# A change to a kernel

A Trainium2 kernel in Tile for eight cores. Each change is traced through the code before it is run; then its result is given, and at the end why.

## The inputs

From the reference program:

~~~python
kernel_name = 'mk_prb_d1_jaxref_r8_150ec5'
~~~

The reference program's inputs, by name, type and shape, before any split over the cores:

~~~text
L0_attn_X: bfloat16 [32, 256, 128]
L0_attn_Wq: bfloat16 [128, 128]
L0_attn_Wk: bfloat16 [128, 128]
L0_attn_Wv: bfloat16 [128, 128]
L0_attn_Wo: bfloat16 [128, 128]
L0_attn_We: bfloat16 [16, 128]
L0_ffn_gate_w: bfloat16 [8, 128]
L0_ffn_w1: bfloat16 [512, 8, 128]
L0_ffn_b1: bfloat16 [8, 512]
L0_ffn_w2: bfloat16 [128, 8, 512]
L0_ffn_b2: bfloat16 [8, 128]
~~~

## The kernel

This version passes the check below.

~~~python
import concourse.bass as bass
import concourse.tile as tile
from concourse import mybir
from concourse.libnrt import ArmIdentity
from concourse.kernels.custom_comms.operand import get_peer_info
BF = mybir.dt.bfloat16
F32 = mybir.dt.float32
U32 = mybir.dt.uint32
ALU = mybir.AluOpType
ACT = mybir.ActivationFunctionType
AX = mybir.AxisListType
ENG = mybir.EngineType
NB, S, D, H, DK, DE = 4, 256, 128, 16, 8, 16
NT = NB * S // 128
E, F = 8, 512
SCALE = 1.0 / (DK ** 0.5)
HT = NT // 2
CAP = 192
NSC = CAP * E // 128
EW = 2 * F
FAR = 1 << 20
PASSES = 3
DEN = (1e-25, 1e30)
NG = 16
PRE = 10
def input_shard_spec():
    ax = ("core_a", "core_b", "hbm")
    return {"L0_attn_X": (ax, None, None), "L0_ffn_w1": (None, ax, None),
            "L0_ffn_w2": (None, ax, None), "L0_ffn_b1": (ax, None)}
def kernel(tc, ins, outs):
    nc = tc.nc
    out = outs[0]
    X = ins["L0_attn_X"]
    phys = {ArmIdentity(i, n=128).logical: ArmIdentity(i, n=128).pa for i in range(128)}
    with (
        tc.sbuf_pool(name="const", bufs=1) as cp,
        tc.sbuf_pool(name="work", bufs=3) as wp,
        tc.sbuf_pool(name="probs", bufs=6) as pp,
        tc.tile_pool(name="dram", bufs=1, space=bass.MemoryType.DRAM) as dp,
        tc.psum_pool(name="ps_s", bufs=3) as ps_s,
        tc.psum_pool(name="ps_m", bufs=1) as ps_m,
    ):
        wall = cp.tile([128, E, EW], BF, name="wall")
        every = cp.tile([128, 8, NB, 2 * D], BF, name="every")
        av_bank = ps_m.tile([128, 2, H, DK + 1], F32, name="av_bank")
        misc = ps_m.tile([128, 512], F32, name="misc")
        def scratch(dt=F32):
            return misc[:] if dt == F32 else misc[:].bitcast(BF)
        def pair_of_banks():
            t = ps_s.tile([128, 2, 512], F32, name="hd", tag="sp")
            return t[:, 0, :], t[:, 1, :]
        with tc.collective(replica_groups=[list(range(8))], shared_outs=[wall[:], every[:]], sems=3) as cc:
          with tc.manual_schedule(engines={ENG.Activation, ENG.PE}):
            x_sb = cp.tile([128, NT, D], BF, name="x_sb")
            Xv = X[:, :, :].rearrange("b (p t) d -> p b (t d)", t=2)
            xb = x_sb[:].rearrange("p (b t) d -> p b (t d)", t=2)
            wnat = cp.tile([128, 4, D], BF, name="wnat")
            wegn = cp.tile([24, D], BF, name="wegn")
            w1n = cp.tile([128, 4, D], BF, name="w1n")
            w2n = cp.tile([128, F], BF, name="w2n")
            mine = cp.tile([128, EW], BF, name="mine")
            b2n = cp.tile([E, D], BF, name="b2n")
            nc.sync.dma_start(out=xb[:, 0:2, :], in_=Xv[:, 0:2, :])
            nc.scalar.dma_start(out=wnat[:, 1, :], in_=ins["L0_attn_Wk"][:, :])
            nc.sync.dma_start(out=wnat[:, 0, :], in_=ins["L0_attn_Wq"][:, :])
            nc.scalar.dma_start(out=wegn[0:16, :], in_=ins["L0_attn_We"][:, :])
            nc.sync.dma_start(out=xb[:, 2:4, :], in_=Xv[:, 2:4, :])
            nc.sync.dma_start(out=wegn[16:24, :], in_=ins["L0_ffn_gate_w"][:, :])
            nc.sync.dma_start(out=w1n[:], in_=ins["L0_ffn_w1"][:, :, :].rearrange("(c p) e d -> p (c e) d", p=128))
            nc.sync.dma_start(out=w2n[:], in_=ins["L0_ffn_w2"][:, :, :].rearrange("d e f -> d (e f)"))
            nc.sync.dma_start(out=mine[127:128, 0:F], in_=ins["L0_ffn_b1"][:, :])
            nc.sync.dma_start(out=wnat[:, 2, :], in_=ins["L0_attn_Wv"][:, :])
            nc.sync.dma_start(out=wnat[:, 3, :], in_=ins["L0_attn_Wo"][:, :])
            nc.sync.dma_start(out=b2n[:], in_=ins["L0_ffn_b2"][:, :])
            epsb = cp.tile([128, 1], F32, name="epsb")
            nc.vector.memset(epsb[:], 1e-5)
            warm = cp.tile([128, 1], F32, name="warm")
            nc.scalar.activation(out=warm[:], in_=epsb[:], func=ACT.Sqrt)
            aq = cp.tile([128, H, 32], BF, name="aq")
            ak = cp.tile([128, H, 32], BF, name="ak")
            nc.vector.memset(aq[:], 0.0)
            nc.vector.memset(ak[:], 0.0)
            zt = cp.tile([128, NSC * D], BF, name="zt")
            nc.vector.memset(zt[:], 0.0)
            G = cp.tile([128, 2, NT, D], BF, name="G")
            nc.vector.memset(G[:], 0.0)
            Xs = [dp.tile([128 * NSC, D], BF, name=f"Xs{h}") for h in range(2)]
            Ys = [dp.tile([128 * NSC, D], BF, name=f"Ys{h}") for h in range(2)]
            for h in range(2):
                nc.sync.dma_start(out=Xs[h][:, :].rearrange("(p s) d -> p (s d)", p=128), in_=zt[:])
            ident = cp.tile([128, 128], BF, name="ident")
            nc.gpsimd.memset(ident[:], 1.0)
            nc.gpsimd.affine_select(out=ident[:], in_=ident[:], pattern=[[-1, 128]], compare_op=ALU.is_equal,
                                    fill=0.0, base=0, channel_multiplier=1)
            ones = cp.tile([128, 128], BF, name="ones")
            nc.gpsimd.memset(ones[:], 1.0)
            iota8 = cp.tile([128, E], F32, name="iota8")
            nc.gpsimd.iota(iota8[:], pattern=[[1, E]], base=0, channel_multiplier=0, allow_small_or_imprecise_dtypes=True)
            su = cp.tile([128, 128], BF, name="su")
            nc.gpsimd.affine_select(out=su[:], in_=ones[:], pattern=[[1, 128]], compare_op=ALU.is_gt,
                                    fill=0.0, base=0, channel_multiplier=-1)
            ce = cp.tile([128, 2, E], F32, name="ce")
            ce4 = ce[:].rearrange("p r (i j) -> p r i j", j=2)
            nc.gpsimd.iota(ce4[:, 0, :, :], pattern=[[3, E // 2], [1, 2]], base=0, channel_multiplier=0, allow_small_or_imprecise_dtypes=True)
            nc.gpsimd.iota(ce4[:, 1, :, :], pattern=[[0, E // 2], [64 * NSC - 1, 2]], base=2 - 128 * NSC, channel_multiplier=0,
                           allow_small_or_imprecise_dtypes=True)
            vaug = cp.tile([128, NT, H, DK + 1], BF, name="vaug")
            nc.gpsimd.memset(vaug[:, :, :, DK:DK + 1], 1.0)
            gT = cp.tile([128, E], BF, name="gT")
            wvT = cp.tile([128, D], BF, name="wvT")
            woT = cp.tile([128, D], BF, name="woT")
            hd = [pair_of_banks() for _ in range(3)]
            tw = scratch(BF)
            nc.tensor.transpose(tw[:, 0:128], wnat[:, 1, :], ident[:])
            nc.tensor.transpose(tw[:, 256:280], wegn[:], ident[0:24, 0:24])
            nc.tensor.transpose(tw[:, 128:256], wnat[:, 0, :], ident[:])
            web = tw[:, 256:256 + DE].unsqueeze(1).to_broadcast([128, H, DE])
            st = cp.tile([128, NT, 6], F32, name="st")
            mv = cp.tile([128, NT, 2], F32, name="mv")
            rstd = cp.tile([128, NT], F32, name="rstd")
            xn = cp.tile([128, NT, D], BF, name="xn")
            xnT = cp.tile([128, NT, 128], BF, name="xnT")
            def emit_st(t0, t1):
                for t in range(t0, t1):
                    nc.vector.bn_stats(out=st[:, t, :], in_=x_sb[:, t, :])
            def emit_ag(t0, t1):
                for t in range(t0, t1):
                    nc.vector.bn_aggr(out=mv[:, t, :], in_=st[:, t, :])
                sl = slice(t0, t1)
                nc.scalar.activation(out=rstd[:, sl], in_=mv[:, sl, 1], func=ACT.Sqrt, bias=epsb[:])
            def emit_norm(t0, t1):
                sl = slice(t0, t1)
                nc.vector.reciprocal(out=rstd[:, sl], in_=rstd[:, sl])
                for t in range(t0, t1):
                    nc.vector.tensor_scalar(out=xn[:, t, :], in0=x_sb[:, t, :], scalar1=mv[:, t, 0:1],
                                            scalar2=rstd[:, t:t + 1], op0=ALU.subtract, op1=ALU.mult)
            def emit_xt(t0, t1, bank):
                tp = bank.bitcast(BF)
                for t in range(t0, t1):
                    nc.tensor.transpose(tp[:, (t - t0) * 128:(t - t0) * 128 + 128], xn[:, t, :], ident[:])
                return lambda: nc.vector.tensor_copy(out=xnT[:, t0:t1, :].rearrange("p t q -> p (t q)"), in_=tp[:, 0:128 * (t1 - t0)])
            qk = cp.tile([128, NG, 2, S], BF, name="qk")
            def emit_qk(n, kbank=None, act=False):
                b, g = divmod(n, 4)
                rhs = xnT[:, 2 * b:2 * b + 2, :].rearrange("p t q -> p (t q)")
                qp = scratch().rearrange("p (i q) -> p i q", i=2)
                kp = qp[:, 0, :] if kbank is None else kbank[:, 0:S]
                for o, w in ((kp, ak), (qp[:, 1, :], aq)):
                    nc.tensor.matmul(o, lhsT=w[:, 4 * g:4 * g + 4, :].rearrange("p h r -> p (h r)"), rhs=rhs, start=True, stop=True)
                if act:
                    return lambda: nc.scalar.copy(out=qk[:, n, :, :], in_=qp)
                if kbank is None:
                    nc.vector.tensor_copy(out=qk[:, n, :, :], in_=qp)
                else:
                    nc.scalar.copy(out=qk[:, n, 0, :], in_=kp)
                    nc.vector.tensor_copy(out=qk[:, n, 1, :], in_=qp[:, 1, :])
            pts = {}
            def emit_s(n):
                sps = [ps_s.tile([128, 2, 2, S], F32, name="sp") for _ in range(2)]
                for kt in range(2):
                    for j in range(4):
                        nc.tensor.matmul(sps[j // 2][:, j % 2, kt, :], lhsT=qk[32 * j:32 * j + 32, n, 0, kt * 128:kt * 128 + 128],
                                         rhs=qk[32 * j:32 * j + 32, n, 1, :], start=True, stop=True)
                for jp in range(2):
                    pt = pp.tile([128, 2, 2, S], BF, name="pt")
                    pts[2 * n + jp] = (pt, sps[jp])
            def emit_exp(u):
                pt, sp = pts[u]
                nc.scalar.activation(out=pt[:], in_=sp[:], func=ACT.Exp, scale=SCALE)
            rc = cp.tile([128, NB, 2, H], F32, name="rc")
            on = cp.tile([128, NB, 2, H, DK], BF, name="on")
            def emit_av(u):
                n, jp = divmod(u, 2)
                b, g = divmod(n, 4)
                pt, _ = pts.pop(u)
                for jj in range(2):
                    h = 4 * g + jp * 2 + jj
                    for qt in range(2):
                        for kt in range(2):
                            nc.tensor.matmul(av_bank[:, qt, h, :], lhsT=pt[:, jj, kt, qt * 128:qt * 128 + 128],
                                             rhs=vaug[:, 2 * b + kt, h, :], start=(kt == 0), stop=(kt == 1))
                if u % 8 == 7:
                    emit_on(b)
            def emit_on(b):
                nc.vector.reciprocal(out=rc[:, b, :, :], in_=av_bank[:, :, :, DK])
                nc.vector.tensor_tensor(out=on[:, b, :, :, :], in0=av_bank[:, :, :, 0:DK],
                                        in1=rc[:, b, :, :].unsqueeze(3).to_broadcast([128, 2, H, DK]), op=ALU.mult)
            acc = cp.tile([128, NT, D], F32, name="acc")
            ot = cp.tile([128, NB, 2 * 128], BF, name="ot")
            def emit_fin1(b):
                ps = scratch(BF)
                for qt in range(2):
                    nc.tensor.transpose(ps[:, qt * 128:qt * 128 + 128], on[:, b, qt, :, :].rearrange("p h r -> p (h r)"), ident[:])
                nc.vector.tensor_copy(out=ot[:, b, :], in_=ps[:, 0:256])
            def emit_fin2(b):
                fin = scratch()[:, 0:256].rearrange("p (t d) -> p t d", d=D)
                for qt in range(2):
                    nc.tensor.matmul(fin[:, qt, :], lhsT=ot[:, b, qt * 128:qt * 128 + 128], rhs=woT[:], start=True, stop=False)
                    nc.tensor.matmul(fin[:, qt, :], lhsT=gateT[:, 2 * b + qt, :], rhs=b2n[:], start=False, stop=True)
                nc.vector.tensor_tensor(out=acc[:, 2 * b:2 * b + 2, :], in0=fin, in1=x_sb[:, 2 * b:2 * b + 2, :], op=ALU.add)
            def emit_v(hf):
                vp = scratch().rearrange("p (t h r) -> p t h r", t=4, h=H)
                for i in range(4):
                    nc.tensor.matmul(vp[:, i, :, :], lhsT=xnT[:, 4 * hf + i, :], rhs=wvT[:], start=True, stop=True)
                nc.vector.tensor_copy(out=vaug[:, 4 * hf:4 * hf + 4, :, 0:DK], in_=vp)
            head = tc.manual_schedule(engines={ENG.DVE})
            head.__enter__()
            emit_st(0, 2)
            emit_ag(0, 2)
            emit_st(2, 4)
            emit_norm(0, 2)
            nc.scalar.copy(out=ak[:, :, 0:DK], in_=tw[:, 0:128].rearrange("p (h r) -> p h r", h=H))
            nc.scalar.copy(out=ak[:, :, DK:DK + DE], in_=web)
            nc.scalar.copy(out=aq[:, :, 0:DK], in_=tw[:, 128:256].rearrange("p (h r) -> p h r", h=H))
            nc.scalar.mul(out=aq[:, :, DK:DK + DE], in_=web, mul=0.1 / SCALE)
            nc.scalar.copy(out=gT[:], in_=tw[:, 256 + DE:256 + DE + E])
            ev = emit_xt(0, 2, hd[0][0])
            emit_st(4, 6)
            ev()
            emit_st(6, 8)
            emit_ag(2, 8)
            emit_qk(0, hd[1][0])
            nc.scalar.activation(out=warm[:], in_=epsb[:], func=ACT.Exp)
            emit_s(0)
            emit_norm(2, 8)
            ev = emit_qk(1, act=True)
            emit_xt(2, 4, hd[2][0])()
            emit_xt(4, 8, hd[2][1])()
            emit_exp(0)
            ev()
            emit_exp(1)
            av_flat = av_bank[:].rearrange("p q h r -> p (q h r)")
            lg_ps = av_flat[:, 0:NT * E].rearrange("p (t e) -> p t e", e=E)
            for t in range(NT):
                nc.tensor.matmul(lg_ps[:, t, :], lhsT=xnT[:, t, :], rhs=gT[:], start=True, stop=True)
            lg = cp.tile([128, NT, E], F32, name="lg")
            nc.vector.tensor_copy(out=lg[:], in_=lg_ps)
            w1d = cp.tile([128, 4, D], BF, name="w1d")
            nc.gpsimd.tensor_tensor(out=w1d[:], in0=w1n[:], in1=w1n[:, :, D - 1:D].to_broadcast([128, 4, D]), op=ALU.subtract)
            def emit_expert_weights():
                t1 = scratch(BF)
                for c in range(4):
                    nc.tensor.transpose(t1[:, c * 128:c * 128 + 128], w1d[:, c, :], ident[:])
                for c in range(4):
                    nc.tensor.transpose(t1[:, F + c * 128:F + c * 128 + 128], w2n[:, c * 128:c * 128 + 128], ident[:])
                nc.vector.tensor_copy(out=mine[0:127, 0:F], in_=t1[0:127, 0:F])
                nc.vector.tensor_copy(out=mine[:, F:EW], in_=t1[:, F:EW])
                cc.remote_dma_broadcast_einops(wall[:], mine[:], remote_sem=cc.sems[0], repeat="R p f -> S p R f")
                cc.wait_inc(cc.sems[0], 16, acquire=[wall[:]])
            def emit_wvo():
                tv = av_flat[:, 64:192].bitcast(BF)
                nc.tensor.transpose(tv[:, 0:128], wnat[:, 2, :], ident[:])
                nc.tensor.transpose(tv[:, 128:256], wnat[:, 3, :], ident[:])
                def ev():
                    nc.vector.tensor_copy(out=wvT[:], in_=tv[:, 0:128])
                    nc.vector.tensor_copy(out=woT[:], in_=tv[:, 128:256])
                return ev
            emit_s(1)
            ev_wvo = emit_wvo()
            ev = emit_qk(2, act=True)
            emit_exp(2)
            ev()
            mx = cp.tile([128, NT, 8], F32, name="mx")
            mi = cp.tile([128, NT, 8], U32, name="mi")
            for t in range(NT):
                nc.vector.max(out=mx[:, t, :], in_=lg[:, t, :])
            for t in range(NT):
                nc.vector.max_index(out=mi[:, t, :], in_max=mx[:, t, :], in_values=lg[:, t, :])
            ev_wvo()
            mif = cp.tile([128, 2, NT], F32, name="mif")
            nc.vector.tensor_copy(out=mif[:].rearrange("p k t -> p t k"), in_=mi[:, :, 0:2])
            oh = cp.tile([128, 2, NT, E], BF, name="oh")
            nc.vector.tensor_tensor(out=oh[:].rearrange("p k t e -> p (k t) e"),
                                    in0=iota8[:].unsqueeze(1).to_broadcast([128, 2 * NT, E]),
                                    in1=mif[:].rearrange("p k t -> p (k t)").unsqueeze(2).to_broadcast([128, 2 * NT, E]), op=ALU.is_equal)
            ms = cp.tile([128, 2, HT, E], BF, name="ms")
            nc.vector.tensor_tensor(out=ms[:].rearrange("p h t e -> p (h t) e"), in0=oh[:, 0, :, :], in1=oh[:, 1, :, :], op=ALU.add)
            emit_v(0)
            ex = cp.tile([128, NT, E], F32, name="ex")
            nc.vector.tensor_tensor(out=ex[:], in0=mx[:], in1=mx[:, :, 0:1].to_broadcast([128, NT, E]), op=ALU.subtract)
            idx = cp.tile([128, 2, NT], U32, name="idx")
            xs = [cp.tile([128, NSC, D], BF, name=f"xs{h}") for h in range(2)]
            rk, q, q1, q2 = (cp.tile([128, NT, E], F32, name=f"rows{i}") for i in range(4))
            qm = cp.tile([128, 2, NT, E], F32, name="qm")
            def emit_rows(r, q, ix):
                bc = [128, NT, E]
                nc.vector.scalar_tensor_tensor(out=q[:], in0=r[:], scalar=float(NSC), in1=ce[:, 0:1, :].to_broadcast(bc), op0=ALU.mult, op1=ALU.add)
                nc.vector.scalar_tensor_tensor(out=q1[:], in0=r[:], scalar=128.0, in1=ce[:, 1:2, :].to_broadcast(bc), op0=ALU.is_ge, op1=ALU.mult)
                nc.vector.tensor_scalar(out=q2[:], in0=r[:], scalar1=float(CAP), scalar2=float(FAR), op0=ALU.is_ge, op1=ALU.mult)
                nc.vector.tensor_tensor(out=q[:], in0=q[:], in1=q1[:], op=ALU.add)
                nc.vector.tensor_tensor(out=q[:], in0=q[:], in1=q2[:], op=ALU.add)
                for k in range(2):
                    nc.vector.tensor_tensor(out=qm[:, k, :, :], in0=oh[:, k, :, :], in1=q[:], op=ALU.mult)
                with nc.allow_low_precision("slot rows are integers, exact in every format used"):
                    nc.vector.tensor_reduce(out=ix[:], in_=qm[:], axis=AX.X, op=ALU.add)
            def emit_scatter(h, ix, dst, xt):
                scs = []
                for t in range(h * HT, h * HT + HT):
                    for k in range(2):
                        i = nc.gpsimd.indirect_dma_start(out=dst[:, :], out_offset=bass.IndirectOffsetOnAxis(ap=ix[:, k, t:t + 1], axis=0),
                                                         in_=xn[:, t, :], in_offset=None, oob_is_err=False)
                        for p in scs:
                            tc.declare_no_dep(i.ins, p.ins, reason="slots of different assignments are different rows")
                        scs.append(i)
                nc.sync.dma_start(out=xt[:].rearrange("p s d -> p (s d)"), in_=dst[:, :].rearrange("(p s) d -> p (s d)", p=128))
            def emit_route():
                pf = av_flat[:, 0:NT * E].rearrange("p (h t e) -> p h t e", h=2, e=E)
                nc.tensor.matmul(pf, lhsT=su[:], rhs=ms[:], start=True, stop=False)
                for tt in range(HT - 1):
                    n = HT - 1 - tt
                    nc.tensor.matmul(pf[:, :, tt + 1:HT, :], lhsT=ones[:], rhs=ms[:, :, tt:tt + 1, :].to_broadcast([128, 2, n, E]),
                                     start=False, stop=(tt == HT - 2))
                nc.vector.tensor_copy(out=rk[:], in_=pf.rearrange("p h t e -> p (h t) e"))
                emit_rows(rk, q, idx)
                nc.vector.memset(xn[:, :, D - 1:D], 1.0)
                for h in range(2):
                    emit_scatter(h, idx, Xs[h], xs[h])
            pr = cp.tile([128, 2, NT], F32, name="pr")
            gateb = cp.tile([128, NT, E], BF, name="gateb")
            gateT = cp.tile([E, NT, 128], BF, name="gateT")
            def emit_probs():
                nc.scalar.activation(out=ex[:], in_=ex[:], func=ACT.Exp)
                sm = cp.tile([128, NT], F32, name="sm")
                nc.vector.tensor_reduce(out=sm[:], in_=ex[:], axis=AX.X, op=ALU.add)
                nc.vector.reciprocal(out=sm[:], in_=sm[:])
                nc.vector.tensor_tensor(out=pr[:], in0=ex[:, :, 0:2].rearrange("p t k -> p k t"),
                                        in1=sm[:].unsqueeze(1).to_broadcast([128, 2, NT]), op=ALU.mult)
                gm = cp.tile([128, 2, NT, E], F32, name="gm")
                nc.vector.tensor_tensor(out=gm[:].rearrange("p k t e -> p (k t) e"), in0=oh[:].rearrange("p k t e -> p (k t) e"),
                                        in1=pr[:].rearrange("p k t -> p (k t)").unsqueeze(2).to_broadcast([128, 2 * NT, E]), op=ALU.mult)
                nc.vector.tensor_tensor(out=gateb[:], in0=gm[:, 0, :, :], in1=gm[:, 1, :, :], op=ALU.add)
            def emit_gatet():
                gt = scratch(BF)
                for t in range(NT):
                    nc.tensor.transpose(gt[0:E, t * 128:t * 128 + 128], gateb[:, t, :], ident[:])
                nc.vector.tensor_copy(out=gateT[:].rearrange("p t q -> p (t q)"), in_=gt[0:E, :])
            xeT = [cp.tile([128, E, CAP], BF, name=f"xeT{h}") for h in range(2)]
            ys = [cp.tile([128, NSC, D], BF, name=f"ys{h}") for h in range(2)]
            def emit_xet(x, xe, banks):
                for i in range(2):
                    xp = banks[i].bitcast(BF).rearrange("p (j q) -> p j q", q=128)
                    for j in range(6):
                        nc.tensor.transpose(xp[:, j, :], x[:, 6 * i + j, :], ident[:])
                    x3 = xp[:, 0:6, :].rearrange("p (i j) q -> p i j q", j=3)
                    xev = xe[:, 4 * i:4 * i + 4, :]
                    nc.vector.tensor_copy(out=xev[:, :, 0:128].rearrange("p (i j) q -> p i j q", j=2), in_=x3[:, :, 0:2, :])
                    nc.vector.tensor_copy(out=xev[:, :, 128:CAP].rearrange("p (i j) q -> p i j q", j=2),
                                          in_=x3[:, :, 2, :].rearrange("p i (j q) -> p i j q", j=2))
            hTs = {}
            def emit_h(xe, e):
                hp = ps_s.tile([128, 4, 256], F32, name="hp", tag="sp")
                for c in range(4):
                    nc.tensor.matmul(hp[:, c, 0:CAP], lhsT=wall[:, e, c * 128:c * 128 + 128], rhs=xe[:, e, :], start=True, stop=True)
                hT = wp.tile([128, 4, CAP], BF, name="hT", bufs=5)
                nc.scalar.activation(out=hT[:], in_=hp[:, :, 0:CAP], func=ACT.Gelu_apprx_tanh)
                hTs[e] = hT
            def emit_y(y, i):
                yp = scratch().rearrange("p (s d) -> p s d", d=D)
                hs = [hTs.pop(2 * i + j) for j in range(2)]
                for j in range(2):
                    for c in range(4):
                        nc.tensor.matmul(yp[:, j, :], lhsT=hs[j][:, c, 0:128], rhs=wall[:, 2 * i + j, F + c * 128:F + c * 128 + 128],
                                         start=(c == 0), stop=(c == 3))
                for c in range(4):
                    for j in range(2):
                        nc.tensor.matmul(yp[64 * j:64 * j + 64, 2, :], lhsT=hs[j][:, c, 128:CAP],
                                         rhs=wall[:, 2 * i + j, F + c * 128:F + c * 128 + 128], start=(c == 0), stop=(c == 3))
                nc.vector.tensor_copy(out=y[:, 3 * i:3 * i + 3, :], in_=yp[:, 0:3, :])
            def emit_experts(x, xe, y):
                emit_xet(x, xe, pair_of_banks())
                emit_h(xe, 0)
                emit_h(xe, 1)
                for i in range(E // 2):
                    if i < E // 2 - 1:
                        emit_h(xe, 2 * i + 2)
                        emit_h(xe, 2 * i + 3)
                    emit_y(y, i)
            def emit_gather(h, ix, y, src, g):
                nc.sync.dma_start(out=src[:, :].rearrange("(p s) d -> p (s d)", p=128), in_=y[:].rearrange("p s d -> p (s d)"))
                for t in range(h * HT, h * HT + HT):
                    for k in range(2):
                        nc.gpsimd.indirect_dma_start(out=g[:, k, t, :], out_offset=None, in_=src[:, :],
                                                     in_offset=bass.IndirectOffsetOnAxis(ap=ix[:, k, t:t + 1], axis=0), oob_is_err=False)
            ysum = cp.tile([128, NT, D], F32, name="ysum")
            def emit_ysum(h, g, o, add=None):
                for t in range(h * HT, h * HT + HT):
                    if add is None:
                        nc.vector.tensor_scalar(out=o[:, t, :], in0=g[:, 0, t, :], scalar1=pr[:, 0, t:t + 1], scalar2=None, op0=ALU.mult)
                    for k in range(0 if add else 1, 2):
                        nc.vector.scalar_tensor_tensor(out=o[:, t, :], in0=g[:, k, t, :], scalar=pr[:, k, t:t + 1], in1=o[:, t, :],
                                                       op0=ALU.mult, op1=ALU.add)
            early = {4: emit_gatet, 6: lambda: emit_fin2(0), 10: lambda: emit_fin2(1), 14: lambda: emit_fin2(2)}
            late = {0: emit_expert_weights, 3: lambda: emit_v(1), 5: lambda: emit_fin1(0),
                    11: lambda: emit_ysum(0, G, ysum), 13: lambda: emit_fin1(2)}
            held = []
            emit_route()
            head.__exit__(None, None, None)
            NOK = NB * 2 * H + 2 * NT
            def emit_guard():
                ok = cp.tile([128, NOK], F32, name="ok")
                cnt = cp.tile([128, 1], F32, name="cnt")
                cntb = cp.tile([128, 1], BF, name="cntb")
                flag = cp.tile([1, 1], mybir.dt.int32, name="flag")
                na = NB * 2 * H
                rcf = rc[:].rearrange("p b t h -> p (b t h)")
                nc.vector.tensor_scalar(out=ok[:, 0:na], in0=rcf, scalar1=1.0 / DEN[1], scalar2=None, op0=ALU.is_ge)
                nc.vector.scalar_tensor_tensor(out=ok[:, 0:na], in0=rcf, scalar=1.0 / DEN[0], in1=ok[:, 0:na], op0=ALU.is_le, op1=ALU.mult)
                nc.vector.tensor_scalar(out=ok[:, na:NOK], in0=idx[:].rearrange("p k t -> p (k t)"), scalar1=float(FAR), scalar2=None, op0=ALU.is_lt)
                nc.vector.tensor_reduce(out=cnt[:], in_=ok[:], axis=AX.X, op=ALU.add)
                nc.vector.tensor_copy(out=cntb[:], in_=cnt[:])
                fp = scratch()
                nc.tensor.matmul(fp[0:1, 0:1], lhsT=cntb[:], rhs=ones[:, 0:1], start=True, stop=True)
                nc.vector.tensor_copy(out=flag[:], in_=fp[0:1, 0:1])
                bad = nc.values_load(flag[0:1, 0:1], min_val=0, max_val=128 * NOK)
                with tc.If(bad < 128 * NOK):
                    emit_general()
            def emit_general():
                for n in range(NG):
                    b, g = divmod(n, 4)
                    for qt in range(2):
                        sp = ps_s.tile([128, 4, S], F32, name="sg", tag="sp")
                        for j in range(4):
                            nc.tensor.matmul(sp[:, j, :], lhsT=qk[32 * j:32 * j + 32, n, 1, qt * 128:qt * 128 + 128],
                                             rhs=qk[32 * j:32 * j + 32, n, 0, :], start=True, stop=True)
                        top = wp.tile([128, 4], F32, name="top")
                        nc.vector.tensor_reduce(out=top[:], in_=sp[:], axis=AX.X, op=ALU.max)
                        nc.vector.tensor_scalar(out=top[:], in0=top[:], scalar1=-SCALE, scalar2=None, op0=ALU.mult)
                        pg = wp.tile([128, 4, S], BF, name="pg")
                        for j in range(4):
                            nc.scalar.activation(out=pg[:, j, :], in_=sp[:, j, :], func=ACT.Exp, scale=SCALE, bias=top[:, j:j + 1])
                        tp = scratch(BF).rearrange("p (j k q) -> p j k q", j=4, k=2)
                        for j in range(4):
                            for kt in range(2):
                                nc.tensor.transpose(tp[:, j, kt, :], pg[:, j, kt * 128:kt * 128 + 128], ident[:])
                        pgt = wp.tile([128, 4, 2, 128], BF, name="pgt")
                        nc.vector.tensor_copy(out=pgt[:], in_=tp)
                        for j in range(4):
                            for kt in range(2):
                                nc.tensor.matmul(av_bank[:, qt, 4 * g + j, :], lhsT=pgt[:, j, kt, :], rhs=vaug[:, 2 * b + kt, 4 * g + j, :],
                                                 start=(kt == 0), stop=(kt == 1))
                    if g == 3:
                        emit_on(b)
                        emit_fin1(b)
                        emit_fin2(b)
                rkp = cp.tile([128, NT, E], F32, name="rkp")
                neg = cp.tile([128, NT, E], F32, name="neg")
                ixp = cp.tile([128, 2, NT], U32, name="ixp")
                Xg = dp.tile([128 * NSC, D], BF, name="Xg")
                Yg = dp.tile([128 * NSC, D], BF, name="Yg")
                for p in range(1, PASSES):
                    nc.vector.tensor_scalar(out=rkp[:], in0=rk[:], scalar1=float(-p * CAP), scalar2=None, op0=ALU.add)
                    nc.vector.tensor_scalar(out=neg[:], in0=rkp[:], scalar1=0.0, scalar2=float(FAR), op0=ALU.is_lt, op1=ALU.mult)
                    nc.vector.tensor_tensor(out=rkp[:], in0=rkp[:], in1=neg[:], op=ALU.add)
                    emit_rows(rkp, q, ixp)
                    for h in range(2):
                        nc.sync.dma_start(out=Xg[:, :].rearrange("(p s) d -> p (s d)", p=128), in_=zt[:])
                        emit_scatter(h, ixp, Xg, xs[h])
                        emit_experts(xs[h], xeT[h], ys[h])
                        gx = wp.tile([128, 2, NT, D], BF, name="gx")
                        nc.vector.memset(gx[:], 0.0)
                        emit_gather(h, ixp, ys[h], Yg, gx)
                        emit_ysum(h, gx, acc, add=True)
            def step(n):
                if n and n + 1 < NG and n + 1 != PRE:
                    emit_s(n + 1)
                if n:
                    emit_exp(2 * n + 1)
                if n and n + 1 < NG and n + 1 != PRE:
                    emit_exp(2 * n + 2)
                if n == 2:
                    emit_probs()
                for u in held:
                    emit_av(u)
                held.clear()
                if n in early:
                    early[n]()
                if n and n != PRE:
                    emit_av(2 * n - 1)
                if n + 3 < NG:
                    emit_qk(n + 3)
                if n and n % 4 == 0:
                    held.append(2 * n)
                else:
                    emit_av(2 * n)
                if n in late:
                    late[n]()
            for n in range(PRE):
                step(n)
            for h in range(2):
                if h == 0:
                    emit_av(2 * PRE - 1)
                    emit_fin1(1)
                emit_experts(xs[h], xeT[h], ys[h])
                emit_gather(h, idx, ys[h], Ys[h], G)
            emit_s(PRE)
            emit_exp(2 * PRE)
            for n in range(PRE, NG):
                step(n)
            emit_av(2 * NG - 1)
            emit_fin1(NB - 1)
            emit_fin2(NB - 1)
          emit_guard()
          emit_ysum(1, G, ysum)
          ob = cp.tile([128, NB, 2 * D], BF, name="ob")
          ov = out[:, :, :].rearrange("(r b) (p t) d -> p r b (t d)", r=8, t=2)
          for h in range(2):
            bs = slice(2 * h, 2 * h + 2)
            for b in range(2 * h, 2 * h + 2):
                nc.vector.tensor_tensor(out=ob[:, b, :], in0=acc[:, 2 * b:2 * b + 2, :].rearrange("p t d -> p (t d)"),
                                        in1=ysum[:, 2 * b:2 * b + 2, :].rearrange("p t d -> p (t d)"), op=ALU.add)
            for arm in tc.SwitchCoreId([ENG.Pool, ENG.SP], n=128):
                rank = arm.logical % 8
                if rank:
                    peer = get_peer_info(arm.pa, phys[arm.logical - rank])
                    cc.remote_dma(every[:, rank, bs, :], ob[:, bs, :], remote_sem=cc.sems[1 + h], pid=peer.peer_pid,
                                  routing_id=peer.peer_routing_id, dma_engine_mask=peer.peer_dma_mask)
                else:
                    n = 0
                    for r in range(1, 8):
                        n += bin(get_peer_info(phys[arm.logical + r], arm.pa).peer_dma_mask).count("1")
                    cc.wait_inc(cc.sems[1 + h], n, acquire=[every[:, 1:8, bs, :]])
                    for b in range(2 * h, 2 * h + 2):
                        nc.sync.dma_start(out=ov[:, 1:8, b, :], in_=every[:, 1:8, b, :])
            nc.scalar.dma_start(out=ov[:, 0, bs, :], in_=ob[:, bs, :])
~~~

## The check

Each version is built for the chip and then run in the instruction-level simulator with its race detector on. The run must end, and the outputs must be finite and agree with the reference within bounds. A version can fail by a data race, a semaphore race, a deadlock, NaN or inf, wrong values, a read of memory that it has not written, or a refusal by the build. The simulator fills memory that was never written with NaN and refuses most reads of bytes that still belong to an earlier tile. Tile gives a tile its slot at its first write; tiles of one tag take their slots in the order in which the code first writes them, while other ready work may be reordered; a deadlock over slots is found when the kernel is built.

## Change 1, to the kernel above

~~~diff
--- before.py
+++ after.py
@@ -20,7 +20,7 @@
 EW = 2 * F
 FAR = 1 << 20
 PASSES = 3
-DEN = (1e-25, 1e30)
+DEN = (1e-25, 200.0)
 NG = 16
 PRE = 10
 def input_shard_spec():
@@ -449,7 +449,7 @@
                 Yg = dp.tile([128 * NSC, D], BF, name="Yg")
                 for p in range(1, PASSES):
                     nc.vector.tensor_scalar(out=rkp[:], in0=rk[:], scalar1=float(-p * CAP), scalar2=None, op0=ALU.add)
-                    nc.vector.tensor_scalar(out=neg[:], in0=rkp[:], scalar1=0.0, scalar2=float(FAR), op0=ALU.is_lt, op1=ALU.mult)
+                    nc.vector.tensor_scalar(out=neg[:], in0=rkp[:], scalar1=0.0, scalar2=float(NB * S), op0=ALU.is_lt, op1=ALU.mult)
                     nc.vector.tensor_tensor(out=rkp[:], in0=rkp[:], in1=neg[:], op=ALU.add)
                     emit_rows(rkp, q, ixp)
                     for h in range(2):
~~~

### Trace

1. Hunk 1 changes `DEN` from `(1e-25, 1e30)` to `(1e-25, 200.0)`; it is used only in `emit_guard`, on `rc` and `ok`. Hunk 2 changes the constant added to negative ranks in `emit_general` from `FAR` (1048576) to `NB * S` = 1024; it touches `neg`, `rkp`, and through `emit_rows` `q` and `ixp`. No tile, tag or semaphore changes.

2. What does hunk 1 do to the flag? `scalar1=1.0 / DEN[1]` with `op0=ALU.is_ge` now marks good only `rc >= 0.005`, so a softmax denominator of at most 200. `rc` is the reciprocal of column `DK` of `av_bank`, the sum of 256 exponentials, since `vaug[..., DK]` is 1. Scores near zero give about 256, and the spread of the scores raises the mean of the exponentials. So `rc` is near 0.0039 or below in many of the 128 * 128 entries.

3. `NOK` = 4*2*16 + 16 = 144, and `cnt` of at most 144 is exact in bf16. One bad entry makes `bad < 128 * NOK` = 18432 true. The block `with tc.If(...)`, whose conditions were loose before, is now entered. Its correctness decides.

4. Does hunk 2 keep ranks out of range? A half has 512 tokens with two distinct experts each, so a rank lies in 0..511. For p = 1, ranks 0..191 become 832..1023; 192..383 become 0..191; 384..511 become 192..319. For p = 2, ranks 0..383 become 640..1023 and 384..511 become 0..127. Every shifted negative is at least 192 = `CAP`, so `q2` adds `FAR`. At p = 2, rank 0: 640*12 = 7680, plus `ce` row 1 of at least -1534, plus 1048576, exceeds 1536 rows. `oob_is_err=False` drops it, and fp32 holds it exactly. The hunk closes without harm.

5. Do the expert passes read unwritten bytes? `Xg` is filled from `zt` before each scatter; `xs[h]` is loaded whole; `ys[h]` is written for all 12 slots; `Yg` is stored whole before the gather; `gx` is memset before dropped rows leave it untouched. `wall` was acquired by `cc.wait_inc(cc.sems[0], 16, ...)`. `pr`, `oh` and `rk` persist. These reads are covered.

6. Values of the redone attention: `top` is minus `SCALE` times the row maximum, the exponent bias. `pg` is transposed into `scratch(BF)`, 4*2*128*2 = 2048 bytes, one bank. `emit_on`, `emit_fin1` and `emit_fin2` rebuild `acc` before the passes add to it. The arithmetic agrees with softmax.

7. Which banks do the score matmuls use? `sp = ps_s.tile([128, 4, S], F32, ...)` is 4*256*4 = 4096 bytes, two banks. `sp[:, j, :]` begins at 1024*j: j = 0 and 1 lie in the first bank, j = 2 and 3 in the second. The operands are `qk[32 * j:32 * j + 32, ...]`, so j = 0 uses row tile 0 and j = 1 row tile 32. The output covers all 128 partitions, hence every quadrant.

8. Is there an ordering between j = 0 and j = 1? They are consecutive on TensorE with no wait, and both write 256 fp32 columns of one bank. The Trainium skill's TensorE page says matmuls on different row groups run concurrently, starting about 4 ns apart. Its PSUM page says two writes from different row tiles of one tiling mode into one bank and quadrant raise a collision at four or more columns. Tile gives two TensorE writes queue order only and leaves this case to the kernel.

9. Does `emit_s` share this? There the tile is `[128, 2, 2, S]` and j selects `sps[j // 2][:, j % 2, ...]`; each j owns a 2048-byte bank. So j = 0..3 use four banks, and the next `kt` meets the same row tile in its bank. The general path departs from that arrangement on its first trip, n = 0, qt = 0, and on all 32 trips. The column-tiled writes in `emit_y` use K = 128 and are not row tiles.

10. Weighing: hunk 2 is sound, and hunk 1 sends the run into `emit_general`. The earliest fault there is the bank shared by row tiles 0 and 32, met before any expert pass. Whether the detector models row-tile overlap within TensorE is not settled by the printed lines; without it, the path should give right values. The forecast is a PSUM bank conflict, with real doubt.

Verdict before the run: it fails with a data race (chance of passing: 42 in 100).

### Result

The version failed with a data race.

~~~text
concourse.bass_interp.WorkerRaceCondition: Worker process crashed during simulation: 1 (exit code 1), 2 (exit code 1), 3 (exit code 1), 4 (exit code 1), 5 (exit code 1), 6 (exit code 1), 7 (exit code 1), 8 (exit code 1)
Worker 1 raised bass_rust.PsumBankConflict: PSUM bank conflict (core 0): PE WRITE(sg_1335) and the earlier PE WRITE(sg_1335) both use PSUM bank 2, partitions 0-31, and nothing orders them: the earlier instruction is PE instruction #1414 and engine PE is only synchronized with PE instructions through #1412. PSUM collision: two Tensor Engine matmuls from different row tiles (stationary operands at SBUF partitions 0 and 32, tiling mode 32x128) write the same PSUM bank quadrant (partitions 0-127 and 0-127) without ordering. The PE array runs different row tiles of one tiling mode concurrently; on  [cut]
Prior Instruction I-1336 :  PE Matmult out=[dt.float32@sg_1335_set:[[1024, 128], [1, 256]]] in=[dt.bfloat16@qk_185_set:[[8192, 32], [1, 256]], dt.bfloat16@qk_185_set+256:[[8192, 32], [1, 128]]] start_tensor_calc=True stop_tensor_calc=True tile_size=(32, 128) tile_position=(0, 0) ldweights=False  layer=timed_kernel
Current Instruction I-1337 :  PE Matmult out=[dt.float32@sg_1335_set+256:[[1024, 128], [1, 256]]] in=[dt.bfloat16@qk_185_set+262144:[[8192, 32], [1, 256]], dt.bfloat16@qk_185_set+262400:[[8192, 32], [1, 128]]] start_tensor_calc=True stop_tensor_calc=True tile_size=(32, 128) tile_position=(32, 0) ldweights=False  layer=timed_kernel
Prior Instruction Traceback:
File "kernel.py", line 502, in kernel
emit_guard()
File "kernel.py", line 416, in emit_guard
emit_general()
File "kernel.py", line 423, in emit_general
nc.tensor.matmul(sp[:, j, :], lhsT=qk[32 * j:32 * j + 32, n, 1, qt * 128:qt * 128 + 128],
Current Instruction
~~~

## Trying a fix

Steps 7 and 8 found this. Instructions I-1336 and I-1337 write sg_1335 from row tiles (0, 0) and (32, 0), at columns 0 and 256 of bank 2. Every j needs its own bank, in the paired tiles emit_s uses; the hunks can stay.

~~~diff
--- before.py
+++ after.py
@@ -419,14 +419,15 @@
                     b, g = divmod(n, 4)
                     for qt in range(2):
-                        sp = ps_s.tile([128, 4, S], F32, name="sg", tag="sp")
+                        sps = [ps_s.tile([128, 2, 2, S], F32, name="sg", tag="sp") for _ in range(2)]
                         for j in range(4):
-                            nc.tensor.matmul(sp[:, j, :], lhsT=qk[32 * j:32 * j + 32, n, 1, qt * 128:qt * 128 + 128],
+                            nc.tensor.matmul(sps[j // 2][:, j % 2, 0, :], lhsT=qk[32 * j:32 * j + 32, n, 1, qt * 128:qt * 128 + 128],
                                              rhs=qk[32 * j:32 * j + 32, n, 0, :], start=True, stop=True)
                         top = wp.tile([128, 4], F32, name="top")
-                        nc.vector.tensor_reduce(out=top[:], in_=sp[:], axis=AX.X, op=ALU.max)
+                        for jp in range(2):
+                            nc.vector.tensor_reduce(out=top[:, 2 * jp:2 * jp + 2], in_=sps[jp][:, :, 0, :], axis=AX.X, op=ALU.max)
                         nc.vector.tensor_scalar(out=top[:], in0=top[:], scalar1=-SCALE, scalar2=None, op0=ALU.mult)
                         pg = wp.tile([128, 4, S], BF, name="pg")
                         for j in range(4):
-                            nc.scalar.activation(out=pg[:, j, :], in_=sp[:, j, :], func=ACT.Exp, scale=SCALE, bias=top[:, j:j + 1])
+                            nc.scalar.activation(out=pg[:, j, :], in_=sps[j // 2][:, j % 2, 0, :], func=ACT.Exp, scale=SCALE, bias=top[:, j:j + 1])
                         tp = scratch(BF).rearrange("p (j k q) -> p j k q", j=4, k=2)
                         for j in range(4):
~~~

Each score matmul now starts a 2048-byte bank of its own, so no two row tiles share one. A trip takes two of the three two-bank slots of tag sp; a reused slot waits for the reduce and the exponentials, so no deadlock arises. PSUM stays at eight banks. The new risk is the rest of emit_general, which the first fault hid: its attention values and the expert passes with 1024 added to negative ranks. Both traced sound. Chance of passing: 82 in 100.

The patched version passed the check.

The pass shows the collision gone and the whole block with both hunks within bounds; hunk 2 was not run alone, so it is not proven separately, and the patched version was not run on a chip. The patch cures the fault and leaves half of each bank unused: three slots of tag sp no longer hold three trips' scores. "Every j needs its own bank" is too strong: an ordering would also do.

## Why change 1 failed

The deciding rule is on the Trainium skill's PSUM page: TensorE writes from different row tiles may not meet in one bank and quadrant at once. The lines stood in the passing kernel, where the loose bounds of `DEN` kept the `If` from being taken. A chip would be harmed: the PSUM page measured error 1004 at four or more columns, and these matmuls write 256.

The trace in hindsight. The forecast was right, and steps 7 and 8 decided it. Step 2 rested on a guess about the size of the scores; the error, raised during simulation on matmuls that the traceback places in `emit_general`, settles that the branch was entered. Step 10 left open whether the detector models row-tile overlap; the message shows that it does. Hunk 2, judged sound in step 4, comes after the fault in the code; the patched version keeps it and passes.

To carry over. When a changed threshold makes a rarely taken branch run, check that branch's matmuls that use only some rows of the array, such as K = 32: outputs from different row tiles of one tiling mode that cover the same quadrant need separate PSUM banks, or an ordering between them.
